# A change to a kernel

A Trainium2 kernel in raw Bass. Each change is traced through the code before it is run; then its result is given, and at the end why.

## The inputs

From the reference program:

~~~python
kernel_name = 'mk_macaron_d1_jaxref_r8_368061'
_drawn_inputs = setup_inputs
def setup_inputs(seed: int=0):
    np.random.seed(seed)
    _w = jnp.asarray
    def _L0_attn_setup():
        import jax, jax.numpy as jnp
        import numpy as np
        B, T, D = (8, 512, 128)
        def log_g(x):
            return jnp.where(x >= 0, jnp.log(jnp.maximum(x, 0) + 0.5), -jax.nn.softplus(-x))
        key = jax.random.key(seed)
        kx, kf, ki, kh = jax.random.split(key, 4)
        s = 1.0 / np.sqrt(D).astype(np.float32)
        return {'x': jax.random.normal(kx, (B, T, D), dtype=jnp.float32), 'Wf': jax.random.normal(kf, (D, D), dtype=jnp.float32) * s, 'Wi': jax.random.normal(ki, (D, D), dtype=jnp.float32) * s, 'Wh': jax.random.normal(kh, (D, D), dtype=jnp.float32) * s}
    _L0_attn_in = _L0_attn_setup()
    def _L0_ffn_setup():
        import jax, jax.numpy as jnp
        import numpy as np
        EPS = 1e-08
        def _ternary_linear(x, w):
            alpha = jnp.mean(jnp.abs(w))
            w_t = jnp.sign(w) * (jnp.abs(w) > 0.5 * alpha).astype(w.dtype)
            w_q = w + jax.lax.stop_gradient(w_t - w)
            d = x.shape[-1]
            rms = jnp.sqrt(jnp.sum(x * x, axis=-1, keepdims=True)) / jnp.sqrt(jnp.asarray(d, x.dtype))
            x_norm = x / (rms + EPS)
            return jnp.einsum('bsd,fd->bsf', x_norm, w_q)
        key = jax.random.key(seed)
        k1, k2, k3 = jax.random.split(key, 3)
        d_model, d_ff = (128, 512)
        B, S = (4, 512)
        x = jax.random.normal(k1, (B, S, d_model), dtype=jnp.float32)
        w_up = jax.random.normal(k2, (d_ff, d_model), dtype=jnp.float32) * 0.02
        w_down = jax.random.normal(k3, (d_model, d_ff), dtype=jnp.float32) * 0.02
        return {'x': x, 'w_up': w_up, 'w_down': w_down}
    _L0_ffn_in = _L0_ffn_setup()
    _d = {'L0_attn_x': _L0_attn_in['x'], 'L0_attn_Wf': _L0_attn_in['Wf'], 'L0_attn_Wi': _L0_attn_in['Wi'], 'L0_attn_Wh': _L0_attn_in['Wh'], 'L0_ffn_w_up': _L0_ffn_in['w_up'], 'L0_ffn_w_down': _L0_ffn_in['w_down']}
    _x0 = _d['L0_attn_x']
    _d['L0_attn_x'] = jax.random.normal(jax.random.fold_in(jax.random.key(seed), 1), (32, 256, 128), dtype=_x0.dtype)
    del _x0
    return _d
def setup_inputs(seed=0):
    import zlib
    import numpy as np
    out = dict(_drawn_inputs(seed))
    spreads = {}
    factors = {}
    for name, (base, spread) in spreads.items():
        noise = np.random.default_rng([zlib.crc32(name.encode()), seed]).standard_normal(out[name].shape)
        drawn = base * np.exp(spread * noise) if base else spread * noise
        out[name] = jnp.asarray(drawn.astype(out[name].dtype))
    for name, factor in factors.items():
        out[name] = (out[name] * factor).astype(out[name].dtype)
    return out
~~~

## The kernel

This version passes the check below.

~~~python
from contextlib import ExitStack
import concourse.bass as bass
from concourse import mybir
F32 = mybir.dt.float32
F16 = mybir.dt.float16
BF16 = mybir.dt.bfloat16
ALU = mybir.AluOpType
ACT = mybir.ActivationFunctionType
AXIS = mybir.AxisListType
P = 128
TILES = 4
GT = TILES * P
LN_EPS = 1e-5
RMS_EPS = 1e-8
H_SPLIT = 0.5
XN_SPLIT = 4096.0
POOL_TILES = 2
BY_ACT = 4
HALF = P // 2
OFF_DIAGONAL = -float(2 ** 60)
def build_macaron(nc, x_in, w_f, w_i, w_h, w_up, w_down, x_out):
    batch, seq, d = x_in.shape
    dff = w_up.shape[0]
    chunks = dff // P
    tiles = batch * seq // P
    groups = tiles // TILES
    assert d == P and chunks == 4 and GT % seq == 0 and groups % 2 == 0
    x_src = x_in.rearrange("b s d -> (b s) d").rearrange("(n p) d -> p n d", p=P)
    x_dst = x_out.rearrange("b s d -> (b s) d").rearrange("(n p) d -> p n d", p=P)
    with ExitStack() as ctx:
        def sb(name, shape, dt=F32):
            return ctx.enter_context(nc.sbuf_tensor(name, shape, dt))
        def sem(name):
            return ctx.enter_context(nc.semaphore(name))
        X = sb("X", [P, tiles, d])
        ident = sb("ident", [P, P])
        ident16 = sb("ident16", [P, P], BF16)
        off_diag = sb("off_diag", [P, TILES, HALF], BF16)
        ones = sb("ones", [P, P])
        half = sb("half", [P, TILES, 3])
        minus_half = sb("minus_half", [P, TILES])
        up_raw = sb("up_raw", [P, chunks, d])
        down_raw = sb("down_raw", [P, dff])
        gate_raw = sb("gate_raw", [P, 3, d])
        magnitude = sb("magnitude", [P, 2, dff])
        signs = sb("signs", [P, 2, dff])
        abs_sum = sb("abs_sum", [P, 2])
        limit = sb("limit", [P, 2])
        up_w = sb("up_w", [P, dff], F16)
        down_w = sb("down_w", [P, chunks, d], F16)
        down_w_half = sb("down_w_half", [P, chunks, d], F16)
        gate_w = sb("gate_w", [P, 3, d])
        st = sb("st", [P, 3, 2, TILES, 6])
        mv = [sb(f"mv{l}", [P, tiles, 4]) for l in range(3)]
        neg_mean = [sb(f"neg_mean{l}", [P, tiles]) for l in range(3)]
        shift = [None, sb("shift1", [P, tiles]), sb("shift2", [P, 2 * TILES])]
        rstd1 = sb("rstd1", [P, tiles])
        scale = [sb("scale0", [P, tiles, 2]), None, sb("scale2", [P, tiles, 2])]
        var_eps = sb("var_eps", [P, 2, TILES])
        root = [sb(f"root{l}", [P, 2, TILES, 4]) for l in range(3)]
        den = [sb(f"den{l}", [P, 2, TILES, 2]) for l in range(3)]
        xn = sb("xn", [P, 2, TILES, d])
        xt_hi = sb("xt_hi", [P, 2, GT], F16)
        xt_lo = sb("xt_lo", [P, 2, GT], F16)
        h_hi = sb("h_hi", [P, 2, chunks, GT], F16)
        h_lo = sb("h_lo", [P, 2, chunks, GT], F16)
        square_junk = sb("square_junk", [P, 2, TILES, P], BF16)
        ssq = sb("ssq", [P, 2, TILES])
        rms = sb("rms", [P, 2, TILES])
        rms_den = sb("rms_den", [P, 4, TILES])
        y_scale = sb("y_scale", [P, 4, TILES])
        xt = sb("xt", [P, 2, GT])
        sig_h = sb("sig_h", [P, 2, GT])
        sig_i = sb("sig_i", [P, 2, GT])
        cand = sb("cand", [P, 2, GT])
        inject = sb("inject", [P, 2, GT])
        hidden = sb("hidden", [P, 2, GT])
        T = ctx.enter_context(nc.psum_tensor("T", [P, GT], F32))
        G = ctx.enter_context(nc.psum_tensor("G", [P, TILES, P], F32))
        U01 = ctx.enter_context(nc.psum_tensor("U01", [P, 2, GT], F32))
        U23 = ctx.enter_context(nc.psum_tensor("U23", [P, 2, GT], F32))
        Y = ctx.enter_context(nc.psum_tensor("Y", [P, 2, TILES, d], F32))
        U = [U01, U23]
        Z = [[U01[:, 0, :], U01[:, 1, :], U23[:, 0, :]],
             [U23[:, 1, :], Y[:, 0].rearrange("p t d -> p (t d)"), Y[:, 1].rearrange("p t d -> p (t d)")]]
        O = G
        def z(g):
            if g == 1:
                return [Z[1][0], Z[0][0], Z[0][1]]
            return [Z[0][0], Z[1][1], Z[0][2]] if g == 2 else Z[g % 2]
        LAST = 2 * groups - 1
        scaled = cand[:, 0, :].rearrange("p (t d) -> p t d", d=d)
        def gram_of(F):
            return T[:].rearrange("p (t e) -> p t e", e=P) if F == LAST else G
        def down_tile(F, t):
            return U01[:, t // 2, t % 2 * d:(t % 2 + 1) * d] if F == LAST else Y[:, F % 2, t, :]
        total = [G[:, 0, 0:1], U23[:, 1, 0:1]]
        x_loaded = [sem(f"x_loaded{g}") for g in range(groups)]
        x_stored = sem("x_stored")
        w_up_loaded, w_down_loaded, w_gate_loaded = sem("w_up_loaded"), sem("w_down_loaded"), sem("w_gate_loaded")
        consts_set, ident_zero, floor_set = sem("consts_set"), sem("ident_zero"), sem("floor_set")
        wsum_done, wtotal_done, limit_done = sem("wsum_done"), sem("wtotal_done"), sem("limit_done")
        mask_done = sem("mask_done")
        signs_done, ternary_done = sem("signs_done"), sem("ternary_done")
        w_turned, gate_taken = sem("w_turned"), sem("gate_taken")
        var_first, den_first, xn_first = sem("var_first"), sem("den_first"), sem("xn_first")
        stats_done = [sem(f"stats_done{l}") for l in range(3)]
        mv_done = [sem(f"mv_done{l}") for l in range(3)]
        var_set = [sem(f"var_set{l}") for l in range(3)]
        root_done = [sem(f"root_done{l}") for l in range(3)]
        den_done = [sem(f"den_done{l}") for l in range(3)]
        rstd_done = [sem(f"rstd_done{l}") for l in range(3)]
        shift_done = [None, sem("shift_done1"), sem("shift_done2")]
        xn_act_ready = sem("xn_act_ready")
        xn_ready, xt_ready, xt_taken, hi_ready = sem("xn_ready"), sem("xt_ready"), sem("xt_taken"), sem("hi_ready")
        up_ready, gelu_done = sem("up_ready"), sem("gelu_done")
        h_hi_done, h_lo_done, w_halved = sem("h_hi_done"), sem("h_lo_done"), sem("w_halved")
        gram_done, ssq_done, rms_ready = sem("gram_done"), sem("ssq_done"), sem("rms_ready")
        rms_den_done, y_scale_done = sem("rms_den_done"), sem("y_scale_done")
        down_done, ffn_added, last_added = sem("down_done"), sem("ffn_added"), sem("last_added")
        scaled_done, pool_added, rows_added = sem("scaled_done"), sem("pool_added"), sem("rows_added")
        last_down = sem("last_down")
        gate_ready, sig_done, cand_done = sem("gate_ready"), sem("sig_done"), sem("cand_done")
        inject_done, scan_done = sem("inject_done"), sem("scan_done")
        turned_back, rnn_added = sem("turned_back"), sem("rnn_added")
        block = ctx.enter_context(nc.Block())
        def cols(g, n=TILES):
            return slice(g * TILES, g * TILES + n)
        def rides_with(F):
            l, k = (0, F) if F < groups else (2, F - groups)
            return (l, k + 5) if k + 5 < groups else None
        def rider(l, g):
            return None if g < 5 else g - 5 if l == 0 else g - 5 + groups
        alone = [F for F in range(2 * groups) if not rides_with(F)]
        def rstd(l, c):
            return rstd1[:, c:c + 1] if l == 1 else scale[l][:, c, 0:1]
        def y_factor(F, t):
            if not rides_with(F):
                return y_scale[:, F % 4, t:t + 1]
            l, g = rides_with(F)
            return scale[l][:, g * TILES + t, 1:2]
        def y_ready(engine, F):
            if rides_with(F):
                l, g = rides_with(F)
                engine.wait_ge(rstd_done[l], g + 1)
            else:
                engine.wait_ge(y_scale_done, alone.index(F) + 1)
        def by_both(n):
            return groups + 2 <= n <= 2 * groups
        def of_ffn(F):
            return F % groups
        def diagonal_by_max(F):
            return F >= 2 * groups - 4 or F == groups - 2
        def last_tile_late(F):
            return 1 <= F < groups - 2 or groups < F < 2 * groups - 5
        def up_within_down(F):
            return 2 * groups - 4 <= F < LAST
        @block.sync
        def _(sp):
            for g in range(groups):
                sp.dma_start(X[:, cols(g), :], x_src[:, cols(g), :]).then_inc(x_loaded[g], 16)
                if g == 1:
                    sp.dma_start(up_raw[:], w_up.rearrange("(c p) d -> p c d", p=P)).then_inc(w_up_loaded, 16)
                    sp.dma_start(down_raw[:], w_down).then_inc(w_down_loaded, 16)
                    for n, w in enumerate((w_h, w_i, w_f)):
                        sp.dma_start(gate_raw[:, n, :], w).then_inc(w_gate_loaded, 16)
            for g in range(groups - 2):
                sp.wait_ge(ffn_added, groups + g + 1)
                sp.dma_start(x_dst[:, cols(g), :], X[:, cols(g), :]).then_inc(x_stored, 16)
            sp.wait_ge(last_added, 1)
            sp.dma_start(x_dst[:, tiles - 4:tiles - 2, :], X[:, tiles - 4:tiles - 2, :]).then_inc(x_stored, 16)
            sp.wait_ge(pool_added, 1)
            sp.dma_start(x_dst[:, tiles - 8:tiles - 6, :], X[:, tiles - 8:tiles - 6, :]).then_inc(x_stored, 16)
            sp.wait_ge(rows_added, 1)
            sp.dma_start(x_dst[:, tiles - 6:tiles - 4, :], X[:, tiles - 6:tiles - 4, :]).then_inc(x_stored, 16)
            sp.wait_ge(x_stored, 16 * (groups + 2))
        @block.gpsimd
        def _(pool):
            eng = nc.gpsimd
            eng.memset(ident[:], 0.0).then_inc(ident_zero, 1)
            eng.memset(ones[:], 1.0).then_inc(consts_set, 1)
            eng.memset(half[:], 0.5).then_inc(consts_set, 1)
            eng.memset(minus_half[:], -0.5).then_inc(consts_set, 1)
            pool.wait_ge(ident_zero, 1)
            eng.affine_select(out=ident[:], in_=ident[:], compare_op=ALU.not_equal, fill=1.0, base=0,
                              pattern=[[-1, P]], channel_multiplier=1).then_inc(consts_set, 1)
            def gram_constants():
                eng.memset(ident16[:], 0.0).then_inc(ident_zero, 1)
                eng.memset(off_diag[:], OFF_DIAGONAL).then_inc(ident_zero, 1)
                pool.wait_ge(ident_zero, 3)
                eng.affine_select(out=ident16[:], in_=ident16[:], compare_op=ALU.not_equal, fill=1.0, base=0,
                                  pattern=[[-1, P]], channel_multiplier=1).then_inc(consts_set, 1)
                for n in range(2):
                    eng.affine_select(out=off_diag[:], in_=off_diag[:], compare_op=ALU.not_equal, fill=0.0, base=-n * HALF,
                                      pattern=[[0, TILES], [-1, HALF]], channel_multiplier=1).then_inc(mask_done, 1)
                    pool.wait_ge(mask_done, n + 1)
            def ln_moments(l, g):
                pool.wait_ge(mv_done[l], g + 1)
                eng.tensor_scalar(mv[l][:, cols(g), 2], mv[l][:, cols(g), 1], RMS_EPS ** 2, LN_EPS * RMS_EPS ** 2,
                                  ALU.mult, ALU.add).then_inc(var_set[l], 1)
                eng.tensor_scalar(neg_mean[l][:, cols(g)], mv[l][:, cols(g), 0], -1.0, 1.0,
                                  ALU.mult, ALU.mult).then_inc(var_set[l], 1)
            def ln_roots(l, g):
                F = rider(l, g)
                w = 2 if F is None else 3
                pool.wait_ge(var_set[l], 2 * (g if l == 0 else g + 1))
                if F is not None:
                    pool.wait_ge(ssq_done, F + 1)
                eng.tensor_tensor(root[l][:, g % 2, :, 0:w], mv[l][:, cols(g), 1:1 + w], half[:, :, 0:w],
                                  ALU.pow).then_inc(root_done[l], 1)
                pool.wait_ge(root_done[l], g + 1)
                if F is None:
                    eng.tensor_tensor(den[l][:, g % 2, :, 0], root[l][:, g % 2, :, 0], root[l][:, g % 2, :, 1],
                                      ALU.add).then_inc(den_done[l], 1)
                else:
                    pool.wait_ge(floor_set, 2)
                    eng.tensor_tensor(den[l][:, g % 2], root[l][:, g % 2, :, 0::2], root[l][:, g % 2, :, 1::2],
                                      ALU.add).then_inc(den_done[l], 1)
            def first_roots():
                pool.wait_ge(var_first, 1)
                eng.tensor_tensor(root[0][:, 0, :, 0:2], mv[0][:, cols(0), 1:3], half[:, :, 0:2], ALU.pow).then_inc(root_done[0], 1)
            def rnn_scales(g):
                pool.wait_ge(var_set[1], 2 * (g + 1))
                eng.tensor_tensor(rstd1[:, cols(g)], var_eps[:, g % 2, :], minus_half[:],
                                  ALU.pow).then_inc(rstd_done[1], 1)
                pool.wait_ge(rstd_done[1], g + 1)
                eng.tensor_tensor(shift[1][:, cols(g)], neg_mean[1][:, cols(g)], rstd1[:, cols(g)],
                                  ALU.mult).then_inc(shift_done[1], 1)
            def norm(n):
                l, g = divmod(n, groups)
                pool.wait_ge(rstd_done[l], g + 1)
                if n >= 2:
                    pool.wait_ge(xt_ready, n - 1)
                for t in range(POOL_TILES if by_both(n) else TILES):
                    c = g * TILES + t
                    m = eng.tensor_scalar(xn[:, n % 2, t, :], X[:, c, :], neg_mean[l][:, c:c + 1], rstd(l, c),
                                          ALU.add, ALU.mult)
                m.then_inc(xn_ready, 1)
            def rms_step(F):
                par = F % 2
                pool.wait_ge(ssq_done, F + 1)
                eng.tensor_tensor(rms[:, par, :], ssq[:, par, :], half[:, :, 0], ALU.pow).then_inc(rms_ready, 1)
                pool.wait_ge(rms_ready, alone.index(F) + 1)
                eng.tensor_scalar(rms_den[:, F % 4, :], rms[:, par, :], 2.0 / dff ** 0.5, 2.0 * H_SPLIT * RMS_EPS,
                                  ALU.mult, ALU.add).then_inc(rms_den_done, 1)
            def inject_step(g):
                pool.wait_ge(cand_done, g + 1)
                pool.wait_ge(sig_done, 3 * g + 2)
                if g >= 2:
                    pool.wait_ge(scan_done, g - 1)
                eng.tensor_tensor(inject[:, g % 2, :], sig_i[:, g % 2, :], cand[:, g % 2, :], ALU.mult).then_inc(inject_done, 1)
            gram_constants()
            for l in (0, 2):
                eng.memset(root[l][:, :, :, 3], 2.0 * H_SPLIT * RMS_EPS).then_inc(floor_set, 1)
            first_roots()
            ln_roots(0, 1)
            norm(1)
            ln_roots(0, 2)
            for g in range(2, 4):
                ln_moments(0, g + 1)
                norm(g)
                ln_roots(0, g + 1)
            norm(4)
            ln_moments(0, 5)
            ln_roots(0, 5)
            ln_moments(0, 6)
            for s in range(3, groups + 12):
                k, r = s, s - groups
                if k < groups - 3:
                    ln_roots(0, k + 3)
                elif k < groups:
                    rms_step(k - 2)
                if r != 1:
                    norm(s + 2)
                if r == 0:
                    rms_step(groups - 2)
                if r >= 0:
                    inject_step(r)
                if r == 0:
                    norm(s + 3)
                if r == 1:
                    rms_step(groups - 1)
                if s >= 12:
                    rnn_scales(s - 12)
                if k + 4 < groups:
                    ln_moments(0, k + 4)
            norm(2 * groups - 2)
            inject_step(groups - 4)
            norm(2 * groups - 1)
            ln_roots(2, 0)
            inject_step(groups - 3)
            norm(2 * groups)
            inject_step(groups - 2)
            ln_roots(2, 1)
            inject_step(groups - 1)
            norm(2 * groups + 1)
            ln_roots(2, 2)
            for q in range(groups):
                if 3 <= q < groups - 3:
                    ln_roots(2, q + 3)
                elif groups - 3 <= q:
                    rms_step(groups + q - 2)
                if q + 2 < groups:
                    norm(2 * groups + q + 2)
                if q < 3:
                    ln_roots(2, q + 3)
                if q < groups - 4:
                    ln_moments(2, q + 4)
            rms_step(2 * groups - 2)
            rms_step(2 * groups - 1)
            pool.wait_ge(scaled_done, 1)
            eng.tensor_tensor(X[:, tiles - 8:tiles - 6, :], X[:, tiles - 8:tiles - 6, :], scaled[:, 0:2, :], ALU.add).then_inc(pool_added, 1)
        @block.scalar
        def _(act):
            eng = nc.scalar
            act.preload_act_table(ACT.Gelu)
            def weight_magnitude(n):
                act.wait_ge(w_turned, n + 1)
                eng.activation(magnitude[:, n, :], Y[:, n].rearrange("p t d -> p (t d)"), ACT.Abs,
                               accum_out=abs_sum[:, n:n + 1]).then_inc(wsum_done, 1)
            def weight_signs(n):
                eng.activation(signs[:, n, :], Y[:, n].rearrange("p t d -> p (t d)"), ACT.Sign).then_inc(signs_done, 1)
            def high_part(F):
                n = F if F < groups else F + groups
                act.wait_ge(xt_ready, n + 1)
                if F >= 2:
                    act.wait_ge(up_ready, 2 * F - 2)
                eng.mul(xt_hi[:, F % 2, :], T[:], XN_SPLIT).then_inc(hi_ready, 1)
            def rnn_moments(g):
                act.wait_ge(mv_done[1], g + 1)
                if g >= 2:
                    act.wait_ge(rstd_done[1], g - 1)
                eng.activation(var_eps[:, g % 2, :], mv[1][:, cols(g), 1], ACT.Copy, bias=LN_EPS).then_inc(var_set[1], 1)
                eng.mul(neg_mean[1][:, cols(g)], mv[1][:, cols(g), 0], -1.0).then_inc(var_set[1], 1)
            def last_moments(g):
                act.wait_ge(mv_done[2], g + 1)
                eng.activation(mv[2][:, cols(g), 2], mv[2][:, cols(g), 1], ACT.Copy, bias=LN_EPS * RMS_EPS ** 2,
                               scale=RMS_EPS ** 2).then_inc(var_set[2], 1)
                eng.mul(neg_mean[2][:, cols(g)], mv[2][:, cols(g), 0], -1.0).then_inc(var_set[2], 1)
            def norm_tile(n, t):
                l, g = divmod(n, groups)
                act.wait_ge(shift_done[l], g + 1)
                act.wait_ge(xt_ready, n - 1)
                c = g * TILES + t
                eng.activation(xn[:, n % 2, t, :], X[:, c, :], ACT.Identity, bias=shift[l][:, c:c + 1],
                               scale=rstd(l, c)).then_inc(xn_act_ready, 1)
            def gelu(F, part):
                act.wait_ge(up_ready, 2 * F + part + 1)
                eng.activation(U[part][:], U[part][:], ACT.Gelu, scale=1.0 / XN_SPLIT).then_inc(gelu_done, 1)
            def h_high(F, part):
                act.wait_ge(gelu_done, 2 * F + part + 1)
                if F >= 2:
                    act.wait_ge(down_done, F - 1)
                eng.mul(h_hi[:, F % 2, 2 * part:2 * part + 2, :], U[part][:], H_SPLIT).then_inc(h_hi_done, 1)
            def scale_rows(F):
                y_ready(act, F)
                act.wait_ge(down_done, F + 1)
                for t in range(TILES):
                    m = eng.activation(scaled[:, t, :], down_tile(F, t), ACT.Identity, scale=y_factor(F, t))
                m.then_inc(scaled_done, 1)
            def gelu_chunk(c):
                if c == 0:
                    act.wait_ge(up_ready, 2 * LAST + 2)
                eng.activation(U[1][:, c, :], U[1][:, c, :], ACT.Gelu, scale=1.0 / XN_SPLIT).then_inc(gelu_done, 1)
            def h_high_chunk(c):
                act.wait_ge(gelu_done, 2 * LAST + 2 + c)
                eng.mul(h_hi[:, LAST % 2, 2 + c, :], U[1][:, c, :], H_SPLIT).then_inc(h_hi_done, 1)
            def copy_turned(g):
                act.wait_ge(xt_ready, groups + g + 1)
                if g >= 2:
                    act.wait_ge(gate_ready, 3 * (g - 1))
                eng.copy(xt[:, g % 2, :], T[:]).then_inc(xt_taken, 1)
            def gate(g, n):
                act.wait_ge(gate_ready, 3 * g + n + 1)
                if n == 1 and g >= 2:
                    act.wait_ge(inject_done, g - 1)
                out = (sig_h[:, g % 2, :], sig_i[:, g % 2, :], z(g)[2])[n]
                eng.activation(out, z(g)[n], ACT.Sigmoid).then_inc(sig_done, 1)
            def turned(n):
                if groups <= n < 2 * groups:
                    copy_turned(n - groups)
                elif n < 3 * groups:
                    high_part(n if n < groups else n - groups)
            def sum_squares(F):
                act.wait_ge(gram_done, F + 1)
                if not rides_with(F) and alone.index(F) >= 2:
                    act.wait_ge(rms_ready, alone.index(F) - 1)
                for t in range(TILES):
                    if rides_with(F):
                        l, g = rides_with(F)
                        m = eng.activation(square_junk[:, F % 2, t, 0:HALF], G[:, t, 0:HALF], ACT.Relu, scale=4.0 / dff,
                                           accum_out=mv[l][:, g * TILES + t, 3:4])
                    else:
                        m = eng.activation(square_junk[:, F % 2, t, 0:HALF], G[:, t, 0:HALF], ACT.Relu,
                                           accum_out=ssq[:, F % 2, t:t + 1])
                m.then_inc(ssq_done, 1)
            def ffn(F, n_next):
                gelu(F, 0)
                turned(n_next)
                h_high(F, 0)
                if F < LAST:
                    gelu(F, 1)
                    h_high(F, 1)
                else:
                    for c in range(2):
                        gelu_chunk(c)
                        h_high_chunk(c)
                if F not in (0, groups) and not diagonal_by_max(F - 1):
                    sum_squares(F - 1)
            weight_magnitude(0)
            weight_signs(0)
            high_part(0)
            weight_magnitude(1)
            weight_signs(1)
            act.wait_ge(w_turned, 3)
            eng.copy(gate_w[:], G[:, 0:3, :]).then_inc(gate_taken, 1)
            ffn(0, 1)
            for k in range(1, groups):
                ffn(k, k + 1)
                if 11 <= k < groups - 1:
                    rnn_moments(k - 11)
            act.preload_act_table(ACT.Sigmoid)
            gate(0, 0)
            turned(groups + 1)
            gate(0, 1)
            norm_tile(groups + 2, 2)
            norm_tile(groups + 2, 3)
            gate(0, 2)
            gate(1, 0)
            turned(groups + 2)
            rnn_moments(4)
            norm_tile(groups + 3, 2)
            gate(1, 1)
            norm_tile(groups + 3, 3)
            gate(1, 2)
            sum_squares(groups - 1)
            rnn_moments(5)
            for r in range(2, groups - 2):
                turned(groups + r + 1)
                norm_tile(groups + r + 2, 2)
                gate(r, 0)
                gate(r, 1)
                norm_tile(groups + r + 2, 3)
                gate(r, 2)
                if r + 4 < groups:
                    rnn_moments(r + 4)
                if r >= 11:
                    last_moments(r - 11)
            turned(2 * groups - 1)
            gate(groups - 2, 0)
            gate(groups - 2, 1)
            norm_tile(2 * groups, 2)
            norm_tile(2 * groups, 3)
            gate(groups - 2, 2)
            gate(groups - 1, 0)
            turned(2 * groups)
            last_moments(3)
            gate(groups - 1, 1)
            gate(groups - 1, 2)
            act.preload_act_table(ACT.Gelu)
            gelu(groups, 0)
            h_high(groups, 0)
            turned(2 * groups + 1)
            gelu(groups, 1)
            h_high(groups, 1)
            for k in range(1, groups):
                ffn(groups + k, 2 * groups + k + 1)
            scale_rows(LAST - 1)
            act.wait_ge(last_added, 2)
            eng.dma_start(x_dst[:, tiles - 2:tiles, :], X[:, tiles - 2:tiles, :]).then_inc(x_stored, 16)
        @block.tensor
        def _(pe):
            def weight_total(n):
                pe.wait_ge(wsum_done, n + 1)
                pe.matmul(total[n], ones[:], abs_sum[:, n:n + 1], start=True, stop=True).then_inc(wtotal_done, 1)
            def turn_first():
                for t in range(TILES):
                    pe.wait_ge(xn_first, t + 1)
                    m = pe.transpose(T[:, t * P:(t + 1) * P], xn[:, 0, t, :], ident[:])
                m.then_inc(xt_ready, 1)
            def turn(n):
                pe.wait_ge(xn_ready, n)
                if by_both(n):
                    pe.wait_ge(xn_act_ready, 2 * (n - groups - 1))
                pe.wait_ge(xt_taken, n)
                for t in range(TILES):
                    m = pe.transpose(T[:, t * P:(t + 1) * P], xn[:, n % 2, t, :], ident[:])
                m.then_inc(xt_ready, 1)
            def up(F, part):
                n = F if F < groups else F + groups
                if part == 0:
                    pe.wait_ge(xt_taken, n + 1)
                if F == 0:
                    pe.wait_ge(ternary_done, 1)
                elif F == groups:
                    pe.wait_ge(sig_done, 3 * groups - 4 + 2 * part)
                    pe.wait_ge(cand_done, groups - 1 + part)
                    if part == 1:
                        pe.wait_ge(scan_done, groups - 1)
                else:
                    pe.wait_ge(h_lo_done, 2 * F + part - 1)
                for c in range(2):
                    f0 = (2 * part + c) * P
                    pe.matmul(U[part][:, c, :], up_w[:, f0:f0 + P], xt_hi[:, F % 2, :], start=True, stop=False)
                    m = pe.matmul(U[part][:, c, :], up_w[:, f0:f0 + P], xt_lo[:, F % 2, :], start=False, stop=True)
                m.then_inc(up_ready, 1)
            def gram(F):
                pe.wait_ge(h_lo_done, 2 * F + 2)
                if F == 0:
                    pe.wait_ge(consts_set, 5)
                    pe.wait_ge(mask_done, 2)
                    pe.wait_ge(gate_taken, 1)
                elif F == groups:
                    pe.wait_ge(rnn_added, groups)
                if F >= 1:
                    pe.wait_ge(ssq_done, F)
                mask(F)
                for t in range(TILES):
                    for c in range(chunks):
                        m = products(F, t, c, t == TILES - 1 and c == chunks - 1)
                m.then_inc(gram_done, 1)
            def mask(F):
                for n in range(2):
                    pe.matmul(gram_of(F)[n * HALF:(n + 1) * HALF, :, 0:HALF], ident16[:, n * HALF:(n + 1) * HALF], off_diag[:],
                              start=True, stop=False, tile_position=(0, n * HALF))
            def products(F, t, c, last):
                for right in (h_hi, h_lo):
                    for n in range(2):
                        e = slice(t * P + n * HALF, t * P + (n + 1) * HALF)
                        m = pe.matmul(gram_of(F)[n * HALF:(n + 1) * HALF, t, 0:HALF], h_hi[:, F % 2, c, e], right[:, F % 2, c, e],
                                      start=False, stop=last and right is h_lo, tile_position=(0, n * HALF))
                return m
            def last_gram(c):
                pe.wait_ge(h_lo_done, 2 * LAST + max(c, 1))
                if c == 0:
                    mask(LAST)
                for t in range(TILES):
                    m = products(LAST, t, c, t == TILES - 1 and c == chunks - 1)
                if c == chunks - 1:
                    m.then_inc(gram_done, 1)
            def down(F, rows=range(TILES)):
                par = F % 2
                if F == 0:
                    pe.wait_ge(w_halved, 1)
                if 2 <= F < LAST and 0 in rows:
                    pe.wait_ge(ffn_added, F - 1)
                for t in rows:
                    for c in range(chunks):
                        for part, w in ((h_hi, down_w), (h_lo, down_w_half)):
                            m = pe.matmul(down_tile(F, t), part[:, par, c, t * P:(t + 1) * P], w[:, c, :],
                                          start=(c == 0 and part is h_hi), stop=(c == chunks - 1 and part is h_lo))
                    if F == LAST and t % 2 == 1:
                        m.then_inc(last_down, 1)
                if TILES - 1 in rows and F < LAST:
                    m.then_inc(down_done, 1)
            def gate(g, n):
                if n == 0:
                    pe.wait_ge(xt_taken, groups + g + 1)
                if g == 0:
                    pe.wait_ge(h_lo_done, 2 * groups - 1 if n < 2 else 2 * groups)
                elif g == 1:
                    if n == 0:
                        pe.wait_ge(h_lo_done, 2 * groups)
                    elif n == 1:
                        pe.wait_ge(cand_done, 1)
                    else:
                        pe.wait_ge(sig_done, 2)
                elif g == 2:
                    if n == 0:
                        pe.wait_ge(sig_done, 5)
                    elif n == 1:
                        pe.wait_ge(ffn_added, groups - 1)
                    else:
                        pe.wait_ge(scan_done, 1)
                elif g == 3:
                    if n == 0:
                        pe.wait_ge(cand_done, 2)
                    elif n == 1:
                        pe.wait_ge(sig_done, 8)
                    else:
                        pe.wait_ge(ffn_added, groups)
                elif n == 0:
                    pe.wait_ge(cand_done, g - 1)
                    pe.wait_ge(sig_done, 3 * (g - 1))
                    pe.wait_ge(scan_done, g - 1)
                pe.matmul(z(g)[n], gate_w[:, n, :], xt[:, g % 2, :], start=True, stop=True).then_inc(gate_ready, 1)
            def turn_back(g):
                pe.wait_ge(scan_done, g + 1)
                if g == 0:
                    pe.wait_ge(ssq_done, groups)
                else:
                    pe.wait_ge(rnn_added, g)
                for t in range(TILES):
                    m = pe.transpose(O[:, t, :], hidden[:, g % 2, t * P:(t + 1) * P], ident[:])
                m.then_inc(turned_back, 1)
            def keep_busy(out, n):
                for _ in range(n):
                    pe.matmul(out, ones[:], ones[:], start=True, stop=True)
            pe.wait_ge(consts_set, 4)
            keep_busy(U01[:, 0, 0:P], 13)
            pe.wait_ge(w_up_loaded, 16)
            for c in range(chunks):
                m = pe.transpose(Y[:, 0, c, :], up_raw[:, c, :], ident[:])
            m.then_inc(w_turned, 1)
            keep_busy(U01[:, 0, 0:P], 3)
            weight_total(0)
            turn_first()
            pe.wait_ge(w_down_loaded, 16)
            for c in range(chunks):
                m = pe.transpose(Y[:, 1, c, :], down_raw[:, c * P:(c + 1) * P], ident[:])
            m.then_inc(w_turned, 1)
            pe.wait_ge(w_gate_loaded, 48)
            pe.wait_ge(limit_done, 1)
            for n in range(3):
                m = pe.transpose(G[:, n, :], gate_raw[:, n, :], ident[:])
            m.then_inc(w_turned, 1)
            up(0, 0)
            weight_total(1)
            turn(1)
            pe.wait_ge(limit_done, 2)
            up(0, 1)
            keep_busy(Y[:, 0, 0, :], 7)
            for k in range(1, groups):
                up(k, 0)
                turn(k + 1)
                if last_tile_late(k - 2):
                    down(k - 2, [TILES - 1])
                up(k, 1)
                gram(k - 1)
                down(k - 1, range(TILES - 1) if last_tile_late(k - 1) else range(TILES))
            turn(groups + 1)
            for n in range(3):
                gate(0, n)
            gate(1, 0)
            turn(groups + 2)
            gate(1, 1)
            gate(1, 2)
            gram(groups - 1)
            down(groups - 1)
            turn_back(0)
            for r in range(2, groups - 1):
                turn(groups + r + 1)
                for n in range(3):
                    gate(r, n)
                if r < groups - 2:
                    turn_back(r - 1)
            gate(groups - 1, 0)
            turn(2 * groups)
            gate(groups - 1, 1)
            gate(groups - 1, 2)
            up(groups, 0)
            turn_back(groups - 3)
            up(groups, 1)
            turn_back(groups - 2)
            turn(2 * groups + 1)
            pe.wait_ge(sig_done, 3 * groups - 1)
            keep_busy(Y[:, 0, 0, :], 4)
            up(groups + 1, 0)
            turn_back(groups - 1)
            for k in range(1, groups):
                if k > 1 and not up_within_down(groups + k - 1):
                    up(groups + k, 0)
                if k + 1 < groups:
                    turn(2 * groups + k + 1)
                if last_tile_late(groups + k - 2):
                    down(groups + k - 2, [TILES - 1])
                up(groups + k, 1)
                gram(groups + k - 1)
                if up_within_down(groups + k):
                    down(groups + k - 1, range(0, 2))
                    up(groups + k + 1, 0)
                    down(groups + k - 1, range(2, TILES))
                elif k < groups - 1:
                    down(groups + k - 1, range(TILES - 1) if last_tile_late(groups + k - 1) else range(TILES))
            down(LAST - 1, [0])
            last_gram(0)
            last_gram(1)
            last_gram(2)
            down(LAST - 1, [1])
            last_gram(3)
            down(LAST - 1, [2, 3])
            down(LAST)
        @block.vector
        def _(dve):
            vec = nc.vector
            def weight_limit(n):
                dve.wait_ge(wtotal_done, n + 1)
                vec.tensor_scalar(limit[:, n:n + 1], total[n], 0.5 / (dff * d), None, ALU.mult).then_inc(limit_done, 1)
            def ternary(n):
                dve.wait_ge(signs_done, n + 1)
                dve.wait_ge(limit_done, n + 1)
                out = down_w[:].rearrange("p c d -> p (c d)") if n else up_w[:]
                vec.scalar_tensor_tensor(out=out, in0=magnitude[:, n, :], scalar=limit[:, n:n + 1], in1=signs[:, n, :],
                                         op0=ALU.is_gt, op1=ALU.mult).then_inc(ternary_done, 1)
            def stats(l, g, part=range(TILES)):
                dve.wait_ge(x_loaded[g], 16)
                for t in part:
                    m = vec.bn_stats(st[:, l, g % 2, t, :], X[:, g * TILES + t, :])
                if TILES - 1 in part:
                    m.then_inc(stats_done[l], 1)
            def mean_var(l, g):
                dve.wait_ge(stats_done[l], g + 1)
                for t in range(TILES):
                    m = vec.bn_aggr(mv[l][:, g * TILES + t, 0:2], st[:, l, g % 2, t, :])
                m.then_inc(mv_done[l], 1)
            def scales(l, g):
                dve.wait_ge(den_done[l], g if l == 0 else g + 1)
                if rider(l, g) is None:
                    vec.reciprocal(scale[l][:, cols(g), 0], den[l][:, g % 2, :, 0]).then_inc(rstd_done[l], 1)
                else:
                    vec.reciprocal(scale[l][:, cols(g), :], den[l][:, g % 2]).then_inc(rstd_done[l], 1)
            def shift_last(g):
                dve.wait_ge(rstd_done[2], g + 1)
                vec.tensor_tensor(shift[2][:, cols(g)], neg_mean[2][:, cols(g)], scale[2][:, cols(g), 0],
                                  ALU.mult).then_inc(shift_done[2], 1)
            def first_variances():
                dve.wait_ge(mv_done[0], 1)
                vec.tensor_scalar(mv[0][:, cols(0), 2], mv[0][:, cols(0), 1], RMS_EPS ** 2, LN_EPS * RMS_EPS ** 2,
                                  ALU.mult, ALU.add).then_inc(var_first, 1)
            def early_moments(g):
                dve.wait_ge(mv_done[0], g + 1)
                vec.tensor_scalar(mv[0][:, cols(g), 2], mv[0][:, cols(g), 1], RMS_EPS ** 2, LN_EPS * RMS_EPS ** 2,
                                  ALU.mult, ALU.add).then_inc(var_set[0], 1)
                vec.tensor_scalar(neg_mean[0][:, cols(g)], mv[0][:, cols(g), 0], -1.0, None, ALU.mult).then_inc(var_set[0], 1)
            def first_norm():
                dve.wait_ge(root_done[0], 1)
                vec.tensor_tensor(den[0][:, 0, :, 0], root[0][:, 0, :, 0], root[0][:, 0, :, 1],
                                  ALU.add).then_inc(den_first, 1)
                dve.wait_ge(den_first, 1)
                vec.reciprocal(scale[0][:, cols(0), 0], den[0][:, 0, :, 0]).then_inc(rstd_done[0], 1)
                dve.wait_ge(rstd_done[0], 1)
                for t in range(TILES):
                    vec.tensor_scalar(xn[:, 0, t, :], X[:, t, :], mv[0][:, t, 0:1], rstd(0, t),
                                      ALU.subtract, ALU.mult).then_inc(xn_first, 1)
            def low_part(F):
                dve.wait_ge(hi_ready, F + 1)
                vec.scalar_tensor_tensor(out=xt_lo[:, F % 2, :], in0=T[:], scalar=XN_SPLIT, in1=xt_hi[:, F % 2, :],
                                         op0=ALU.mult, op1=ALU.subtract).then_inc(xt_taken, 1)
            def h_low(F, part):
                dve.wait_ge(h_hi_done, 2 * F + part + 1)
                vec.scalar_tensor_tensor(out=h_lo[:, F % 2, 2 * part:2 * part + 2, :], in0=h_hi[:, F % 2, 2 * part:2 * part + 2, :],
                                         scalar=-1.0 / H_SPLIT, in1=U[part][:], op0=ALU.mult, op1=ALU.add).then_inc(h_lo_done, 1)
            def halve_down():
                dve.wait_ge(ternary_done, 2)
                vec.tensor_scalar(down_w_half[:], down_w[:], H_SPLIT, None, ALU.mult).then_inc(w_halved, 1)
            def h_low_chunk(c):
                dve.wait_ge(h_hi_done, 2 * LAST + 2 + c)
                vec.scalar_tensor_tensor(out=h_lo[:, LAST % 2, 2 + c, :], in0=h_hi[:, LAST % 2, 2 + c, :],
                                         scalar=-1.0 / H_SPLIT, in1=U[1][:, c, :], op0=ALU.mult, op1=ALU.add).then_inc(h_lo_done, 1)
            def sum_squares(F):
                dve.wait_ge(gram_done, F + 1)
                dve.wait_ge(rms_ready, alone.index(F) - 1)
                vec.tensor_reduce(ssq[:, F % 2, :], gram_of(F)[:, :, 0:HALF], AXIS.X, ALU.max).then_inc(ssq_done, 1)
            def scale_y(F):
                dve.wait_ge(rms_den_done, alone.index(F) + 1)
                vec.reciprocal(y_scale[:, F % 4, :], rms_den[:, F % 4, :]).then_inc(y_scale_done, 1)
            def add_ffn(F, rows=range(TILES)):
                y_ready(dve, F)
                if F < LAST:
                    dve.wait_ge(down_done, F + 1)
                for t in rows:
                    if F == LAST:
                        dve.wait_ge(last_down, t // 2 + 1)
                    xt_ = X[:, of_ffn(F) * TILES + t, :]
                    m = vec.scalar_tensor_tensor(out=xt_, in0=down_tile(F, t), scalar=y_factor(F, t), in1=xt_,
                                                 op0=ALU.mult, op1=ALU.add)
                    if F == LAST and t % 2 == 1:
                        m.then_inc(last_added, 1)
                if F < LAST and TILES - 1 in rows:
                    m.then_inc(ffn_added, 1)
            def add_scaled_rows():
                dve.wait_ge(scaled_done, 1)
                vec.tensor_tensor(X[:, tiles - 6:tiles - 4, :], scaled[:, 2:4, :], X[:, tiles - 6:tiles - 4, :],
                                  ALU.add).then_inc(rows_added, 1)
            def candidate(g):
                dve.wait_ge(sig_done, 3 * g + 1)
                if g >= 2:
                    dve.wait_ge(inject_done, g - 1)
                vec.scalar_tensor_tensor(out=cand[:, g % 2, :], in0=z(g)[0], scalar=0.5, in1=sig_h[:, g % 2, :],
                                         op0=ALU.add, op1=ALU.max).then_inc(cand_done, 1)
            def scan(g):
                dve.wait_ge(inject_done, g + 1)
                dve.wait_ge(sig_done, 3 * g + 3)
                if g >= 2:
                    dve.wait_ge(turned_back, g - 1)
                for b in range(GT // seq):
                    part = slice(b * seq, (b + 1) * seq)
                    m = vec.tensor_tensor_scan(hidden[:, g % 2, part], z(g)[2][:, part], inject[:, g % 2, part],
                                               0.5, ALU.mult, ALU.add)
                m.then_inc(scan_done, 1)
            def add_rnn(g):
                dve.wait_ge(turned_back, g + 1)
                vec.tensor_tensor(X[:, cols(g), :], O[:], X[:, cols(g), :], ALU.add).then_inc(rnn_added, 1)
            later = [(l, g, t) for l in (1, 2) for g in range(groups) for t in range(TILES)]
            def later_stats(s):
                room = 0 if s < groups - 9 else 1 if s < groups - 5 else 5 if groups - 4 <= s < groups else 4
                for _ in range(min(room, len(later))):
                    l, g, t = later.pop(0)
                    if t == 0:
                        dve.wait_ge(ffn_added if l == 1 else rnn_added, g + 1)
                    m = vec.bn_stats(st[:, l, g % 2, t, :], X[:, g * TILES + t, :])
                    if t == TILES - 1:
                        m.then_inc(stats_done[l], 1)
                        mean_var(l, g)
            def in_halves(E):
                return rides_with(E) and E % groups >= 2
            def finish_ffn(E):
                if in_halves(E):
                    add_ffn(E, range(2, TILES))
                    return
                if not rides_with(E):
                    scale_y(E)
                if E == LAST - 2:
                    scale_y(E + 1)
                add_ffn(E)
            stats(0, 0)
            mean_var(0, 0)
            first_variances()
            stats(0, 1)
            mean_var(0, 1)
            early_moments(1)
            first_norm()
            weight_limit(0)
            ternary(0)
            scales(0, 1)
            low_part(0)
            stats(0, 2)
            mean_var(0, 2)
            early_moments(2)
            weight_limit(1)
            stats(0, 3)
            mean_var(0, 3)
            low_part(1)
            scales(0, 2)
            h_low(0, 0)
            ternary(1)
            h_low(0, 1)
            halve_down()
            stats(0, 4)
            mean_var(0, 4)
            scales(0, 3)
            low_part(2)
            h_low(1, 0)
            stats(0, 5, range(3))
            h_low(1, 1)
            stats(0, 5, [3])
            mean_var(0, 5)
            scales(0, 4)
            stats(0, 6)
            mean_var(0, 6)
            for k in range(2, groups):
                if k + 1 < groups:
                    low_part(k + 1)
                h_low(k, 0)
                if 3 < k < groups - 3:
                    scales(0, k + 3)
                if in_halves(k - 2):
                    add_ffn(k - 2, range(2))
                h_low(k, 1)
                if k <= 3:
                    scales(0, k + 3)
                if diagonal_by_max(k - 1):
                    sum_squares(k - 1)
                if k + 5 < groups:
                    stats(0, k + 5)
                    mean_var(0, k + 5)
                if k == groups - 1:
                    finish_ffn(k - 2)
                    candidate(0)
                    later_stats(k)
                else:
                    later_stats(k)
                    finish_ffn(k - 2)
            scan(0)
            candidate(1)
            finish_ffn(groups - 2)
            later_stats(groups + 1)
            scan(1)
            add_rnn(0)
            finish_ffn(groups - 1)
            candidate(2)
            later_stats(groups + 2)
            add_rnn(1)
            for s in range(groups + 3, 2 * groups - 2):
                r = s - groups
                scan(r - 1)
                candidate(r)
                later_stats(s)
                add_rnn(r - 1)
            scales(2, 0)
            shift_last(0)
            scan(groups - 3)
            candidate(groups - 2)
            later_stats(2 * groups - 2)
            scan(groups - 2)
            low_part(groups)
            candidate(groups - 1)
            scales(2, 1)
            add_rnn(groups - 3)
            scan(groups - 1)
            h_low(groups, 0)
            low_part(groups + 1)
            scales(2, 2)
            add_rnn(groups - 2)
            h_low(groups, 1)
            add_rnn(groups - 1)
            later_stats(2 * groups)
            scales(2, 3)
            for q in range(1, groups):
                s, F = 2 * groups + q, groups + q
                if q == 2:
                    scales(2, q + 2)
                if F < LAST:
                    low_part(F + 1)
                h_low(F, 0)
                if 2 < q < groups - 3:
                    scales(2, q + 3)
                if in_halves(F - 2):
                    add_ffn(F - 2, range(2))
                if F < LAST:
                    h_low(F, 1)
                    if q == 2:
                        scales(2, q + 3)
                    if diagonal_by_max(F - 1):
                        sum_squares(F - 1)
                else:
                    h_low_chunk(0)
                    sum_squares(F - 1)
                    h_low_chunk(1)
                    sum_squares(F)
                later_stats(s)
                if q >= 2:
                    finish_ffn(F - 2)
            finish_ffn(LAST)
            add_scaled_rows()
def kernel(**inputs):
    import numpy as np
    import concourse.bacc as bacc
    from concourse.bass_utils import run_bass_kernel_spmd as run
    names = ["L0_attn_x", "L0_attn_Wf", "L0_attn_Wi", "L0_attn_Wh", "L0_ffn_w_up", "L0_ffn_w_down"]
    nc = bacc.Bacc("TRN2", target_bir_lowering=False, num_devices=1)
    arrays, args = {}, []
    for name in names:
        a = np.ascontiguousarray(inputs[name])
        arrays[f"in_{name}"] = a
        args.append(nc.dram_tensor(f"in_{name}", a.shape, mybir.dt.from_np(a.dtype), kind="ExternalInput").ap())
    out = nc.dram_tensor("out_x", arrays["in_L0_attn_x"].shape, F32, kind="ExternalOutput").ap()
    build_macaron(nc, *args, out)
    return run(nc, [arrays], core_ids=[0]).results[0]["out_x"]
~~~

## The check

Each version is built for the chip and then run in the instruction-level simulator with its race detector on. The run must end, and the outputs must be finite and agree with the reference within bounds. A version can fail by a data race, a semaphore race, a deadlock, NaN or inf, wrong values, a read of memory that it has not written, or a refusal by the build. The simulator fills memory that was never written with NaN and refuses most reads of bytes that still belong to an earlier tile.

## Change 1, to the kernel above

~~~diff
--- before.py
+++ after.py
@@ -549,7 +549,7 @@
                         for part, w in ((h_hi, down_w), (h_lo, down_w_half)):
                             m = pe.matmul(down_tile(F, t), part[:, par, c, t * P:(t + 1) * P], w[:, c, :],
                                           start=(c == 0 and part is h_hi), stop=(c == chunks - 1 and part is h_lo))
-                    if F == LAST and t % 2 == 1:
+                    if F == LAST:
                         m.then_inc(last_down, 1)
                 if TILES - 1 in rows and F < LAST:
                     m.then_inc(down_done, 1)
@@ -760,7 +760,7 @@
                     dve.wait_ge(down_done, F + 1)
                 for t in rows:
                     if F == LAST:
-                        dve.wait_ge(last_down, t // 2 + 1)
+                        dve.wait_ge(last_down, t + 1)
                     xt_ = X[:, of_ffn(F) * TILES + t, :]
                     m = vec.scalar_tensor_tensor(out=xt_, in0=down_tile(F, t), scalar=y_factor(F, t), in1=xt_,
                                                  op0=ALU.mult, op1=ALU.add)
@@ -794,7 +794,9 @@
             later = [(l, g, t) for l in (1, 2) for g in range(groups) for t in range(TILES)]
             def later_stats(s):
                 room = 0 if s < groups - 9 else 1 if s < groups - 5 else 5 if groups - 4 <= s < groups else 4
-                for _ in range(min(room, len(later))):
+                later_tiles(room)
+            def later_tiles(n):
+                for _ in range(min(n, len(later))):
                     l, g, t = later.pop(0)
                     if t == 0:
                         dve.wait_ge(ffn_added if l == 1 else rnn_added, g + 1)
@@ -852,6 +854,8 @@
                 if k + 1 < groups:
                     low_part(k + 1)
                 h_low(k, 0)
+                if k == 2:
+                    stats(0, k + 5, range(3))
                 if 3 < k < groups - 3:
                     scales(0, k + 3)
                 if in_halves(k - 2):
@@ -861,9 +865,15 @@
                     scales(0, k + 3)
                 if diagonal_by_max(k - 1):
                     sum_squares(k - 1)
+                if k == 2:
+                    finish_ffn(k - 2)
+                    stats(0, k + 5, [3])
+                elif k + 5 < groups:
+                    stats(0, k + 5)
                 if k + 5 < groups:
-                    stats(0, k + 5)
                     mean_var(0, k + 5)
+                if k == 2:
+                    continue
                 if k == groups - 1:
                     finish_ffn(k - 2)
                     candidate(0)
@@ -913,6 +923,8 @@
                 if F < LAST:
                     low_part(F + 1)
                 h_low(F, 0)
+                if q == 2:
+                    later_tiles(3)
                 if 2 < q < groups - 3:
                     scales(2, q + 3)
                 if in_halves(F - 2):
@@ -928,9 +940,13 @@
                     sum_squares(F - 1)
                     h_low_chunk(1)
                     sum_squares(F)
-                later_stats(s)
-                if q >= 2:
+                if q == 2:
                     finish_ffn(F - 2)
+                    later_tiles(1)
+                else:
+                    later_stats(s)
+                    if q > 2:
+                        finish_ffn(F - 2)
             finish_ffn(LAST)
             add_scaled_rows()
 def kernel(**inputs):
~~~

### Trace

1. The diff in order. `batch * seq // P` = 32·256/128 = 64 tiles, so groups = 16 and LAST = 31.
 - `down`: `last_down` goes up after every tile of F = 31 instead of after tiles 1 and 3.
 - `add_ffn`: the wait for F = 31 becomes `t + 1` instead of `t // 2 + 1`; it guards reads of `U01`.
 - `later_stats`: its loop body becomes `later_tiles(n)`, which touches `later`, `st`, `stats_done` and `mv`.
 - Loop over k, at k = 2: `stats(0, 7, range(3))` after `h_low(2, 0)`; then `finish_ffn(0)`, `stats(0, 7, [3])`, `mean_var(0, 7)` and `continue`.
 - Loop over q, at q = 2: `later_tiles(3)` after `h_low(18, 0)`, then `finish_ffn(16)`, then `later_tiles(1)`.

2. `last_down` counts. `down(LAST)` runs t = 0..3, each tile ending in a matmul that now carries one increment, so the values are 1, 2, 3, 4. The waits are 1, 2, 3, 4. TensorE matmuls complete in program order by the Trainium skill's TensorE page, so value t+1 means that tile t's products have landed. No other line waits on `last_down`. Counts and bytes agree: no deadlock and no read of an unfinished tile.

3. Does that wait still cover the bank? For F = 31, `down_tile` returns `U01[:, t // 2, t % 2 * d:(t % 2 + 1) * d]`. `U01` is [128, 2, 512] fp32, and 512·4 = 2048 bytes, one bank per middle index. Tile 0 lies in bytes 0–511 of U01's first bank and tile 1 in bytes 512–1023 of the same bank. Tiles 2 and 3 share the second bank in the same way. All four quadrants are written, since the output has 128 partitions.

4. The orders before and after. Formerly t = 0 waited for `last_down` 1, given after tile 1's last matmul, so TensorE had left the first bank before VectorE read it. t = 2 waited for 2, given after tile 3. Now t = 0 waits for 1, given after tile 0 alone. TensorE's next instructions are eight matmuls, (h_hi, h_lo) × 4 chunks, into tile 1, with no wait before them: `2 <= F < LAST` is false for F = 31. VectorE's `scalar_tensor_tensor` reads tile 0 as `in0` from that same bank. The same happens for t = 2 against tile 3.

5. Does another edge order the read after tile 1's matmuls? `add_ffn(31)` first calls `y_ready`, which waits `y_scale_done` for 31. That comes from `scale_y(31)`, whose `rms_den` comes from Pool's `rms_step(31)`, which follows `ssq_done` 32. That comes from `sum_squares(31)`, which waits `gram_done` 32, the increment in `last_gram(3)`. On TensorE `last_gram(3)` precedes `down(LAST - 1, [2, 3])` and `down(LAST)`, so this chain gives nothing about the end of tile 1. `down_done` is skipped by `if F < LAST`. `finish_ffn(29)` needs `down_done` 30, earlier still. In the other direction nothing on TensorE waits for VectorE between the tiles. The pair is unordered.

6. Is the conflict only one of time? After `gram_done` 32 TensorE has 16 matmuls of `down(30, [2, 3])` and then 8 per tile. VectorE and Pool meanwhile do the reduce, two Pool steps, `finish_ffn(29)` and a reciprocal. Which side is later is not fixed by the code, and tile 1 could already be finished when the read starts. t = 2 follows t = 1 by one instruction, while tile 3 follows tile 2 at once on TensorE. The Trainium skill's PSUM page states that a TensorE write and a VectorE read in one bank × quadrant collide even at disjoint columns, and that semaphores must guard by bank rather than address. The order is therefore required and is now absent.

7. k = 2 hunk. `st[:, 0, 1]` for g = 7 was last read by `mean_var(0, 5)`, issued earlier on VectorE, before `stats(0, 6)`. `stats(0, 7, range(3))` gives no increment because tile 3 is not in the part; tile 3 then brings `stats_done[0]` to 8, and `mean_var(0, 7)` waits 8. X of group 7 waits `x_loaded[7]` at 16. At k = 2 the skipped `later_stats(2)` has room 0 (2 < 7), so `continue` drops nothing.

8. Could the earlier `finish_ffn(0)` stall? `rides_with(0)` = (0, 5), so it waits `rstd_done[0]` 6, given by `scales(0, 5)` just before it at k = 2. That needs `den_done[0]` 5 from Pool's `ln_roots(0, 5)`, which uses `ssq_done` 1 and `var_set[0]` 10. None of it depends on `mean_var(0, 7)`; Pool's `ln_moments(0, 7)` sits later, at s = 3. `down(0)` is whole at TensorE's k = 1, because `last_tile_late(0)` is false, and gives `down_done` 1. The suspicion closes.

9. q = 2 hunk. Tiles taken from `later`: s = 7..10 give 4, s = 11 gives 4, s = 12..15 give 20, s = 17 and 18 give 8, s = 19..29 give 44, s = 30, 32 and 33 give 12: 92 in all. Entry 92 is (2, 7, 0), aligned to a group. `later_tiles(3)` waits `rnn_added` 8, already reached, and takes t = 0..2; `later_tiles(1)` takes t = 3, increments `stats_done[2]` to 8 and runs `mean_var(2, 7)`. Slot `st[:, 2, 1]` was last used by g = 5. X of group 7 is disjoint from group 0, which `finish_ffn(16)` updates.

10. `finish_ffn(16)` rides with (2, 5), and `scales(2, 5)` is issued in the same trip before it. Pool's `ln_moments(2, 7)` falls at q = 3, behind work that does not need it for this trip. For q = 1 only `later_stats` runs, as before, and for q > 2 the order is unchanged. These moves hold.

11. Weighing. The reordered statistics close on slot reuse and on counts. The finer `last_down` handshake keeps the bytes right but lets VectorE read tile 0 (or 2) while TensorE writes tile 1 (or 3) in the same PSUM bank, with no edge between them. The forecast is a reported bank conflict near the end of the run; the remaining doubt is whether the overlap in fact occurs when the detector looks.

Verdict before the run: it fails with a data race (chance of passing: 25 in 100).

### Result

The version failed with a data race.

~~~text
PsumBankConflict: PSUM bank conflict (core 0): DVE READ(U01) and the earlier PE WRITE(U01) both use PSUM bank 2, partitions 0-31, and nothing orders them: the earlier instruction is PE instruction #3720 and engine DVE is only synchronized with PE instructions through #3712.
Prior Instruction I-5822 :  PE Matmult out=[dt.float32@U01_set+128:[[1024, 128], [1, 128]]] in=[dt.float16@down_w_half_set+384:[[512, 128], [1, 128]], dt.float16@h_lo_set+3712:[[4096, 128], [1, 128]]] start_tensor_calc=False stop_tensor_calc=True tile_size=(128, 128) tile_position=(0, 0)  update:S[last_down]++1
Current Instruction I-7019 : DVE TensorScalarPtr wait:S[last_down]>=1 out=[dt.float32@X_set+7680:[[8192, 128], [1, 128]]] in=[dt.float32@U01_set:[[1024, 128], [1, 128]], dt.float32@y_scale_set+12:[[16, 128], [1, 1]], dt.float32@X_set+7680:[[8192, 128], [1, 128]]] op0=AluOpType.mult reverse0=False op1=AluOpType.add reverse1=False apply_transpose=False is_tensor_scalar_addr=False is_scalar_tensor_tensor=True is_tensor_tensor_scan=False negate_second_output=False 
~~~

## Trying a fix

Steps 3 to 6 of the trace already found this fault. DVE I-7019 waits `last_down` >= 1 and reads tile 0 in bank 2, while PE #3720 writes tile 1 at `U01_set+128`; the wait covers PE only through #3712. Each of the four tiles needs its own bank.

~~~diff
--- before.py
+++ after.py
@@ -94,5 +94,5 @@
             return T[:].rearrange("p (t e) -> p t e", e=P) if F == LAST else G
         def down_tile(F, t):
-            return U01[:, t // 2, t % 2 * d:(t % 2 + 1) * d] if F == LAST else Y[:, F % 2, t, :]
+            return U[t // 2][:, t % 2, 0:d] if F == LAST else Y[:, F % 2, t, :]
         total = [G[:, 0, 0:1], U23[:, 1, 0:1]]
         x_loaded = [sem(f"x_loaded{g}") for g in range(groups)]
~~~

Tiles 0 to 3 now take the two banks of `U01` and the two of `U23`, so each `last_down` wait covers its bank. The new risk is `U23` still being in use. `last_gram(3)` waits `h_lo_done` 65, given by `h_low_chunk(1)` after ACT's work on `U23`, and precedes `down(LAST)` on TensorE. Counts are unchanged, both tensors are already allocated, and the statistics moves held in steps 7 to 10. Only a hidden second fault seems left. Chance of passing: 94 in 100.

The patched version passed the check.

The run confirms that the fault is gone and that the kernel passes the check; the patched version was not run on a chip. The patch cures the fault: the four per-tile waits stay, no order is added, and no part of the change is given up. "Each of the four tiles needs its own bank" holds only while those waits stay. Restoring the wait per pair in `down` and `add_ffn` would also mend it.

## Why change 1 failed

A bank × quadrant must be ordered between TensorE's write and VectorE's read, even for disjoint columns. The rule comes from the message and from the PSUM page of the Trainium skill. In the starting kernel the increment after odd tiles only gave that order.

By that page, a chip that overlaps the two raises `PSUM_COLLISION` and can return wrong data. Whether the timing overlaps was not run.

The trace in hindsight. The forecast was right. Step 4 decided it, with steps 3 and 5: the wait is met after tile 0 while tile 1's eight matmuls into that bank remain, and no other edge covers them.

Step 11's doubt, "whether the overlap in fact occurs when the detector looks", is settled: the message objects because "nothing orders them". The statistics moves of steps 7 to 10 stand unchanged in the patched version, which passed. The conflict of step 4 is absent there for both pairs, since all four tiles have separate banks.

To carry over. When a change makes a handshake finer, from a pair of tiles to each tile, check that TensorE's later writes go to another PSUM bank or another quadrant than the tile being read, or are ordered against the read: a wait that covers the bytes read does not order VectorE against TensorE's next write in the same bank × quadrant.
